# A change to a kernel

A Trainium2 kernel in raw Bass. Each change is traced through the code before it is run; then its result is given, and at the end why.

## The inputs

From the reference program:

~~~python
kernel_name = 'mk_flamingo_gated_d1_seqx_r2_9a1a53'
~~~

The reference program's inputs, by name, type and shape:

~~~text
x: float32 [8, 512, 512]
ctx_1024: float32 [8, 512, 512]
g_xattn: float32 [1]
g_ffn: float32 [1]
L0_xattn_w_sim: float32 [1536]
L0_xattn_b_sim: float32 [1]
L0_xattn_W_qv: float32 [2048, 512]
L0_xattn_b_qv: float32 [512]
L0_ffn_Wq: float32 [512, 512]
L0_ffn_Wk: float32 [512, 512]
L0_ffn_Ws: float32 [512, 40]
L0_ffn_Wd: float32 [512, 40]
L0_ffn_Wv: float32 [5, 512, 64]
L0_ffn_Wo: float32 [5, 64, 512]
~~~

## The kernel

This version passes the check below. Parts that the changes do not touch are left out, as marked.

~~~python
from contextlib import ExitStack
import concourse.bass as bass
from concourse import mybir
F32 = mybir.dt.float32
F32R = mybir.dt.float32r
I32 = mybir.dt.int32
BF16 = mybir.dt.bfloat16
ALU = mybir.AluOpType
ACT = mybir.ActivationFunctionType
AX_X = mybir.AxisListType.X
P = 128
EPS = 1e-5
PASSES = ((0, 0), (0, 1), (1, 0))
def mean_rstd(dve, stats, size, mean, work, rstd, done, count):
# ... lines 15 to 17 left out
        for instruction in instructions:
# ... lines 19 to 21 left out
    by_kind = stats.rearrange("p t k -> p k t")
    group(dve.tensor_tensor(both, by_kind[:, 1:3], by_kind[:, 4:6], ALU.add),
          dve.tensor_tensor(diff, by_kind[:, 1], by_kind[:, 4], ALU.subtract))
    group(dve.tensor_scalar(mean, both[:, 0], 0.5, None, ALU.mult),
          dve.tensor_scalar(var, both[:, 1], 1.0 / size, EPS, ALU.mult, ALU.add),
          dve.tensor_tensor(diff, diff, diff, ALU.mult))
    group(dve.scalar_tensor_tensor(var, diff, 0.25, var, ALU.mult, ALU.add))
    group(dve.tensor_scalar(guess.bitcast(I32), var.bitcast(I32), 1, None, ALU.logical_shift_right))
    group(dve.tensor_scalar(rstd.bitcast(I32), guess.bitcast(I32), -1.0, float(0x5F3759DF), ALU.mult, ALU.add))
    for _ in range(3):
        group(dve.tensor_tensor(guess, rstd, rstd, ALU.mult))
        group(dve.scalar_tensor_tensor(guess, guess, -0.5, var, ALU.mult, ALU.mult))
        group(dve.scalar_tensor_tensor(rstd, guess, 1.5, rstd, ALU.add, ALU.mult))
ROOT_STEPS = 17
def cross_attention(nc, x, ctx, ctx_t, g_xattn, w_sim, w_sim_cols, b_sim, w_qv, b_qv, x1):
    B, T, D = x.shape
    NT, ND = T // P, D // P
    SLOTS = 4
    W_CHUNKS = 2 * ND
    CHUNKS = NT + ND + NT
    assert W_CHUNKS % SLOTS == 0 and CHUNKS % SLOTS == 0 and NT == SLOTS == ND
    with ExitStack() as mem:
        def sb(name, shape, dt=F32):
            return mem.enter_context(nc.sbuf_tensor(name, shape, dt))
        def sem(name):
            return mem.enter_context(nc.semaphore(name))
        ident = sb("ident", [P, P])
        ones = sb("ones", [P, P])
        w1_row = sb("w1_row", [P, D])
# ... lines 51 to 56 left out
        we_raw = sb("we_raw", [P, ND, D])
        wc_raw = sb("wc_raw", [P, ND, D])
        wh = sb("wh", [P, 2, ND, D], F32R)
        weh = sb("weh", [P, 2, ND, D], F32R)
        wec = sb("wec", [P, 2, ND, D], F32R)
        stage = sb("stage", [P, SLOTS, D])
        x_sb = sb("x_sb", [P, NT, D])
        e_sb = sb("e_sb", [P, 2, D])
        e_t = sb("e_t", [P, ND, T])
        e_t2 = sb("e_t2", [P, 2, ND, T], F32R)
        es_t2 = sb("es_t2", [P, 2, ND, T], F32R)
        a_t2 = es_t2
# ... lines 69 to 74 stand in the diff
        stats = sb("stats", [P, NT, 6])
        mean = sb("mean", [P, NT])
        work = sb("work", [P, 5, NT])
        rstd = sb("rstd", [P, NT])
        ew1 = sb("ew1", [P, NT])
        nmax = sb("nmax", [P, NT])
        den = sb("den", [P, NT])
        rden = sb("rden", [P, NT])
        mtot = sb("mtot", [P, NT])
        pmax = sb("pmax", [P, 1])
        gmax = sb("gmax", [1, 1])
        ngmax = sb("ngmax", [P, 1])
        bexp = sb("bexp", [P, NT])
        bsum = sb("bsum", [P, 1])
        rtot = sb("rtot", [P, 1])
        batt = sb("batt", [P, NT])
# ... lines 91 to 94 left out
        ps_t = mem.enter_context(nc.psum_tensor("ps_t", [P, 4, P], F32))
        ps_b = mem.enter_context(nc.psum_tensor("ps_b", [P, T], F32))
# ... lines 97 to 100 left out
        bias_ready = sem("bias_ready")
        slot_loaded = [sem(f"slot_loaded{s}") for s in range(SLOTS)]
        x_loaded = sem("x_loaded")
        x1_stored = sem("x1_stored")
        hi_cast = sem("hi_cast")
        lo_taken = sem("lo_taken")
        stats_done = sem("stats_done")
        newton = sem("newton")
        e_ready = sem("e_ready")
        ew1_ready = sem("ew1_ready")
        et_ps = sem("et_ps")
        et_copied = sem("et_copied")
# ... lines 113 to 119 stand in the diff
        rden_ready = sem("rden_ready")
        a_ready = sem("a_ready")
        at_ps = sem("at_ps")
        at_hi = sem("at_hi")
        at_lo = sem("at_lo")
        ht_ps = sem("ht_ps")
        ht_hi = sem("ht_hi")
        ht_lo = sem("ht_lo")
        eh_ready = sem("eh_ready")
        eh_hi = sem("eh_hi")
        eh_lo = sem("eh_lo")
        b_dve = sem("b_dve")
        b_pe = sem("b_pe")
        bexp_ready = sem("bexp_ready")
        hc_ready = sem("hc_ready")
        wec_ready = sem("wec_ready")
        wec_hi = sem("wec_hi")
        wec_lo = sem("wec_lo")
# ... lines 138 to 147 left out
        def slot_wait(eng, b, n):
            turn = n // SLOTS + 1 if b is None else b * (CHUNKS // SLOTS) + (W_CHUNKS + n) // SLOTS + 1
            eng.wait_ge(slot_loaded[n % SLOTS], turn * 16)
        block = mem.enter_context(nc.Block())
        @block.sync
        def _(sp):
            sp.dma_start(gate_raw[:], g_xattn.partition_broadcast(P)).then_inc(const_loaded, 16)
            sp.dma_start(w_cols[:], w_sim_cols).then_inc(const_loaded, 16)
            sp.dma_start(w1_row[:], w_sim[0:D].partition_broadcast(P)).then_inc(const_loaded, 16)
            sp.dma_start(bsim_col[:], b_sim.partition_broadcast(P)).then_inc(const_loaded, 16)
            sp.dma_start(bias_row[:], b_qv.partition_broadcast(P)).then_inc(const_loaded, 16)
            def load_weights():
                for n in range(W_CHUNKS):
                    if n >= SLOTS:
                        sp.wait_ge(lo_taken, n - SLOTS + 1)
                    sp.dma_start(stage[:, n % SLOTS, :], w_blocks[1 + n // ND, :, n % ND, :]).then_inc(
                        slot_loaded[n % SLOTS], 16)
                sp.dma_start(we_raw[:], w_blocks[0]).then_inc(wraw_loaded, 16)
                sp.dma_start(wc_raw[:], w_blocks[3]).then_inc(wraw_loaded, 16)
            def load_sequence(b):
                for t in range(NT):
                    sp.wait_ge(lo_taken, b * 2 * ND + W_CHUNKS - NT + t + 1)
                    sp.dma_start(stage[:, t, :], of(x_dram, b)[:, t, :]).then_inc(slot_loaded[t], 16)
                for k in range(ND):
                    sp.wait_ge(e_ready, b * NT + k + 1)
                    sp.dma_start(stage[:, k, :], of(ct_dram, b)[:, k, :]).then_inc(slot_loaded[k], 16)
                for t in range(NT):
                    sp.wait_ge(lo_taken, W_CHUNKS + b * 2 * ND + t + 1)
                    sp.dma_start(stage[:, t, :], of(c_dram, b)[:, t, :]).then_inc(slot_loaded[t], 16)
# ... lines 177 to 185 left out
            with sp.Fori(0, B - 1) as b:
                load_sequence(b + 1)
                store(b)
                sp.wait_ge(x1_stored, (b + 1) * NT * 16)
                load_residual(b + 1)
            store(B - 1)
            sp.wait_ge(x1_stored, B * NT * 16)
        @block.gpsimd
        def _(pool):
            pool.memset(ident[:], 0.0).then_inc(ident_ready, 1)
            pool.memset(ones[:], 1.0).then_inc(ident_ready, 1)
# ... lines 197 to 223 stand in the diff
            act.activation(gate[:], gate_raw[:], ACT.Tanh).then_inc(gate_ready, 1)
            def cast_chunk(b, n, slot_n, dst):
                slot_wait(act, b, slot_n)
# ... lines 227 to 236 stand in the diff
                for n in range(2 * ND):
                    dst = c_t2[:, :, n, :] if n < ND else c_2[:, :, n - ND, :]
                    cast_chunk(b, n, NT + n, dst)
            def softmax_exp(b, t):
                act.wait_ge(nmax_ready, b * NT + t + 1)
                if t >= 2:
                    act.wait_ge(at_ps, b * NT + t - 1)
                act.activation(a_sb[:, t % 2, :], ps_s[:, t % 2, :], ACT.Exp, bias=nmax[:, t:t + 1],
                               accum_out=den[:, t:t + 1]).then_inc(a_exp, 1)
# ... lines 246 to 303 stand in the diff
                    nmax_ready, 1)
            def normalise(b, t):
                dve.wait_ge(a_exp, b * NT + t + 1)
                dve.reciprocal(rden[:, t:t + 1], den[:, t:t + 1]).then_inc(rden_ready, 1)
                dve.wait_ge(rden_ready, b * NT + t + 1)
                dve.tensor_scalar(a_sb[:, t % 2, :], a_sb[:, t % 2, :], rden[:, t:t + 1], None,
                                  ALU.mult).then_inc(a_ready, 1)
            def probs_lo(b, t):
# ... lines 312 to 382 stand in the diff
            pe.wait_ge(ident_ready, 3)
            def product(out, left, right, start, stop):
                n = 0
                for k in range(ND):
                    for l, r in PASSES:
                        n += 1
                        last = pe.matmul(out, left(l, k), right(r, k), start=start and n == 1,
                                         stop=stop and n == ND * len(PASSES))
                return last
            def turn_e(b, t):
                pe.wait_ge(e_ready, b * NT + t + 1)
                if t:
                    pe.wait_ge(et_copied, b * NT + t)
                for k in range(ND):
                    last = pe.transpose(ps_t[:, k, :], e_sb[:, t % 2, k * P:(k + 1) * P], ident[:])
                last.then_inc(et_ps, 1)
            def scores(b, t):
                if t == 0:
                    pe.wait_ge(es_lo, b * ND + ND)
                    pe.wait_ge(lo_taken, W_CHUNKS + b * 2 * ND + ND)
                if t >= 2:
                    pe.wait_ge(a_exp, b * NT + t - 1)
                product(ps_s[:, t % 2, :], lambda l, k: es_t2[:, l, k, t * P:(t + 1) * P],
                        lambda r, k: c_t2[:, r, k, :], True, True).then_inc(s_ready, 1)
            def turn_a(b, t):
                pe.wait_ge(a_ready, b * NT + t + 1)
                if t == 0:
                    pe.wait_ge(et_copied, b * NT + NT)
                else:
                    pe.wait_ge(at_lo, b * NT + t)
                for k in range(NT):
                    last = pe.transpose(ps_t[:, k, :], a_sb[:, t % 2, k * P:(k + 1) * P], ident[:])
                last.then_inc(at_ps, 1)
            def attend(b, k):
                if k == 0:
                    pe.wait_ge(at_lo, b * NT + NT)
                    pe.wait_ge(lo_taken, W_CHUNKS + b * 2 * ND + 2 * ND)
                if k >= 2:
                    pe.wait_ge(ht_lo, b * ND + k - 1)
                product(ps_h[:, k % 2, :], lambda l, j: c_2[:, l, j, k * P:(k + 1) * P],
                        lambda r, j: a_t2[:, r, j, :], True, True).then_inc(ht_ps, 1)
            def row_weights(b, step):
                if step == 0:
                    pe.wait_ge(b_dve, b * 6 + 2)
                    pe.transpose(ps_b[0:1, 0:P], pmax[:], ident[:]).then_inc(b_pe, 1)
                elif step == 1:
                    pe.wait_ge(b_dve, b * 6 + 3)
                    pe.matmul(ps_b[:, 0:1], ones[0:1, :], gmax[:], start=True, stop=True).then_inc(b_pe, 1)
                elif step == 2:
                    pe.wait_ge(bexp_ready, b + 1)
                    pe.matmul(ps_b[:, 0:1], ones[:], bsum[:], start=True, stop=True).then_inc(b_pe, 1)
                else:
                    pe.wait_ge(b_dve, b * 6 + 6)
                    for t in range(NT):
                        last = pe.matmul(ps_b[:, t * P:(t + 1) * P], batt[:, t:t + 1].broadcast_to([P, P]), ident[:],
                                         start=True, stop=True)
                    last.then_inc(b_pe, 1)
            def feats(b, t, part):
# ... lines 441 to 457 stand in the diff
                    scores(b, t)
# ... lines 459 to 478 stand in the diff
                        feats(b, t, part)
            for t in range(NT):
                turn_e(0, t)
            with pe.Fori(0, B - 1) as b:
                mid(b)
                feats_first(b, True)
                feats_last(b)
            mid(B - 1)
            feats_first(B - 1, False)
            feats_last(B - 1)
def expert_attention(nc, x1, g_ffn, wq, wk, w_vsd, wo, out):
    B, T, D = x1.shape
    NT, ND = T // P, D // P
    H, DH = 8, 64
# ... lines 493 to 496 left out
    STEPS = H * NT
    KZ = -(-NV // P)
    REST = NV - (KZ - 1) * P
    SCALE = float(DH) ** -0.5
    SLOTS = NT
    W_CHUNKS = 3 * ND + KZ
# ... lines 503 to 506 left out
    PAIR = 2 * NT
    LAST = PAIR * (PAIRS - 1) + TURN_O_AT
    PARTS = 2
    VALUE_AT = [None, 2, 6, 10, 15, 19, 23, 26]
    NORMALISE_AT = PAIR * (PAIRS - 1) - 4
    GATES_AT = PAIR * PAIRS + 1
    def shared(front):
        plan = [[] for _ in range(LAST + 1)]
        for p in range(PAIRS):
            plan[PAIR * p + TURN_O_AT].append(("turn_o", p, 0))
        for p in range(1, PAIRS):
            for part in range(PARTS):
                plan[PAIR * (p - 1) + LAG + part].append(("q", p, part))
                plan[PAIR * (p - 1) + LAG + PARTS + part].append(("k", p, part))
        if front:
            at = PAIR * (PAIRS - 1)
# ... lines 523 to 525 left out
            for part in range(PARTS):
                plan[at + 2 * NT + part].append(("q", 0, part))
                plan[at + 2 * NT + PARTS + part].append(("k", 0, part))
# ... lines 529 to 542 left out
    def bank_of(what, front, ahead):
        return (AHEAD.index(what) if ahead else len(AHEAD) + uses(front).index(what)) % RING
    with ExitStack() as mem:
        def sb(name, shape, dt=F32):
            return mem.enter_context(nc.sbuf_tensor(name, shape, dt))
        def sem(name):
            return mem.enter_context(nc.semaphore(name + "_2"))
# ... lines 550 to 557 left out
        stage = sb("stage_2", [P, SLOTS, D])
# ... lines 559 to 581 left out
        stats = sb("stats_2", [P, NT, 6])
        mean = sb("mean_2", [P, NT])
        work = sb("work_2", [P, 5, NT])
        rstd = sb("rstd_2", [P, NT])
        nmax = sb("nmax_2", [P, STEPS])
# ... lines 587 to 595 left out
        slot_loaded = [sem(f"slot_loaded{s}") for s in range(SLOTS)]
        xres_loaded = sem("xres_loaded")
        out_stored = sem("out_stored")
        hi_cast = sem("hi_cast")
        lo_taken = sem("lo_taken")
        stats_done = sem("stats_done")
# ... lines 602 to 622 left out
        s_ready = sem("s_ready")
# ... lines 624 to 645 left out
        def weight_chunk(n):
            k = n % ND
            rows = REST if n == W_CHUNKS - 1 else P
            src, dst = ((w_vsd, wx2), (wq, wq2), (wk, wk2), (wo, wo2))[n // ND]
            return src[k * P:k * P + rows, :], stage[0:rows, n % SLOTS, 0:src.shape[1]], dst[0:rows, :, k, :]
        def tile_slot(t):
            return (W_CHUNKS + t) % SLOTS
        def wait_chunk(eng, n):
            eng.wait_ge(slot_loaded[n % SLOTS], (n // SLOTS + 1) * 16)
        def wait_tile(eng, b, t):
            eng.wait_ge(slot_loaded[tile_slot(t)], b * 16 + ((W_CHUNKS + t) // SLOTS + 1) * 16)
# ... lines 657 to 665 stand in the diff
            sp.dma_start(gate_raw[:], g_ffn.partition_broadcast(P)).then_inc(const_loaded, 16)
            for n in range(W_CHUNKS):
                if n >= SLOTS:
                    sp.wait_ge(lo_taken, n - SLOTS + 1)
                src, raw, _ = weight_chunk(n)
                sp.dma_start(raw, src).then_inc(slot_loaded[n % SLOTS], 16)
            def load_tiles(b, ahead):
                for t in range(NT):
                    if ahead:
                        sp.wait_ge(lo_taken, W_CHUNKS - SLOTS + t + 1)
                    else:
                        sp.wait_ge(yt_ps, b * NT - NT + t + 1)
                    sp.dma_start(stage[:, tile_slot(t), :], of(x1_dram, b)[:, t, :]).then_inc(
# ... lines 679 to 703 left out
            with sp.Fori(0, B - 1) as b:
                sequence(b, True)
            sequence(B - 1, False)
            sp.wait_ge(out_stored, B * NT * 16)
        def mix_head(eng, b, h):
# ... lines 709 to 712 left out
            eng.wait_ge(attn_ready, b * PAIRS + p + 1)
            eng.wait_ge(coef_ready, b * H + h + 1)
            if h:
                eng.wait_ge(z_steps, count)
            eng.tensor_tensor(into, attn[:, p % 2, :, a, :].unsqueeze(2).broadcast_to([P, NT, E, DH]),
                              coef[:, h, :, :].unsqueeze(3).broadcast_to([P, NT, E, DH]), ALU.mult).then_inc(z_steps, 1)
            if h:
                eng.wait_ge(z_steps, count + 1)
                eng.tensor_tensor(zv, zv, z_tmp[:], ALU.add).then_inc(z_steps, 1)
        POOL_HEADS = H // 2
        @block.gpsimd
        def _(pool):
# ... lines 725 to 733 left out
            for n in range(W_CHUNKS):
                _, raw, dst = weight_chunk(n)
                pool.wait_ge(hi_cast, n + 1)
                pool.tensor_tensor(dst[:, 1], raw, dst[:, 0].bitcast(F32),
                                   ALU.subtract).then_inc(lo_taken, 1)
            def mix_values(b, h, ahead):
# ... lines 740 to 744 left out
                if h < POOL_HEADS and ahead:
# ... lines 746 to 749 left out
                for e in range(E):
                    into = v_tmp[:] if e else acc
                    pool.tensor_tensor(into, xv[:, :, e, :],
                                       pick[:, 0, :, h, e:e + 1].broadcast_to([P, NT, DH]), ALU.mult).then_inc(v_steps, 1)
                    pool.wait_ge(v_steps, count + (2 * e if e else 1))
                    if e:
                        pool.tensor_tensor(acc, acc, v_tmp[:], ALU.add).then_inc(v_steps, 1)
                        pool.wait_ge(v_steps, count + 2 * e + 1)
                pool.wait_ge(v_hi, b * H + h + 1)
                pool.tensor_tensor(v_st[:, h % 4, :, 1, :], acc, v_st[:, h % 4, :, 0, :].bitcast(F32),
                                   ALU.subtract).then_inc(v_steps, 1)
# ... lines 761 to 770 left out
            with pool.Fori(0, B - 1) as b:
                sequence(b, True)
            sequence(B - 1, False)
        @block.scalar
        def _(act):
            act.wait_ge(const_loaded, 16)
            act.activation(gate[:], gate_raw[:], ACT.Tanh).then_inc(gate_ready, 1)
            for n in range(W_CHUNKS):
                _, raw, dst = weight_chunk(n)
                wait_chunk(act, n)
                if n == W_CHUNKS - 1:
                    act.wait_ge(ident_ready, 4)
                act.activation(dst[:, 0], raw, ACT.Copy).then_inc(hi_cast, 1)
            def scores_exp(b, n):
                act.wait_ge(nmax_ready, b * STEPS + n + 1)
                if n >= 2:
                    act.wait_ge(pt_ps, b * STEPS + n - 1)
                act.activation(probs[:, n % 2, :], ps_s[:, n % 2, :], ACT.Exp, bias=nmax[:, n:n + 1],
                               accum_out=den[:, n // NT, n % NT:n % NT + 1]).then_inc(p_exp, 1)
            def probs_hi(b, n):
                h, t = n // NT, n % NT
                act.wait_ge(pt_ps, b * STEPS + n + 1)
                if t == 0 and h >= 2:
                    act.wait_ge(o_ps, b * H + h - 1)
                act.activation(pt2[:, h % 2, 0, :, t * P:(t + 1) * P], ps_p[:, n % 2], ACT.Copy).then_inc(pt_hi, 1)
            def value_hi(b, h, ahead):
                act.wait_ge(v_steps, b * H * 2 * E + (h + 1) * 2 * E - 1)
                act.activation(v_st[:, h % 4, :, 0, :], v_acc[:, h % 2], ACT.Copy).then_inc(v_hi, 1)
            def part_hi(b, what, front, ahead):
                name, n = what
                bank = bank_of(what, front, ahead)
                ps = ps_r[:, bank, :]
                if name == "turn_y":
                    act.wait_ge(yt_ps, b * NT + n + 1)
                    if n == 0 and not ahead:
                        act.wait_ge(k_ps, b * PAIRS)
                    act.activation(y_t2[:, 0, :, n * P:(n + 1) * P], ps.rearrange("p (k t) -> p k t", k=ND),
                                   ACT.Copy).then_inc(yt_hi, 1)
                elif name == "experts":
                    act.wait_ge(ex_ps, b * NT + n + 1)
                    if n == 0 and not ahead:
                        act.wait_ge(v_steps, b * H * 2 * E)
                        act.wait_ge(pick_ready, b)
                    act.activation(logits[:, :, n * H:(n + 1) * H, :],
                                   ps[:, NV:NV + 2 * NL].rearrange("p (s h e) -> p s h e", s=2, h=H),
                                   ACT.Copy).then_inc(logits_ready, 1)
                    act.activation(xv[:, n], ps[:, 0:NV].rearrange("p (e k) -> p e k", e=E),
# ... lines 818 to 830 stand in the diff
                elif name == "turn_o":
                    act.wait_ge(to_ps, b * PAIRS + n + 1)
                    if n >= 2:
                        act.wait_ge(z_steps, b * (2 * H - 1) + 4 * (n - 1) - 1)
                    act.activation(attn[:, n % 2], ps.rearrange("p (t a k) -> p t a k", t=NT, a=2),
                                   ACT.Copy).then_inc(attn_ready, 1)
            def out_half(b, h):
                act.wait_ge(o_ps, b * H + h + 1)
                if h:
                    act.wait_ge(o_ready, b * H + h)
                act.activation(o_tmp[DH:P, :], ps_o[0:DH, :], ACT.Copy).then_inc(o_half, 1)
            def gates_exp(b):
                act.wait_ge(logits_ready, b * NT + NT)
                act.activation(sig[:], logits[:, 0], ACT.Exp, scale=-1.0).then_inc(sig_exp, 1)
            def sequence(b, front):
                for n in range(LAST + 2):
                    if 0 <= n - LAG < STEPS:
                        probs_hi(b, n - LAG)
                    if n < STEPS:
# ... lines 850 to 859 left out
                for k in range(KZ):
                    act.wait_ge(zt_ps, b * KZ + k + 1)
                    act.activation(z_t2[:, 0, k, :], ps_r[:, bank_of(("turn_z", k), front, False), :],
                                   ACT.Copy).then_inc(zt_hi, 1)
# ... lines 864 to 870 left out
            with act.Fori(0, B - 1) as b:
                sequence(b, True)
            sequence(B - 1, False)
        @block.vector
        def _(dve):
            def normalise(b):
                for t in range(NT):
                    wait_tile(dve, b, t)
                    dve.bn_stats(stats[:, t, :], stage[:, tile_slot(t), :]).then_inc(stats_done, 1)
                dve.wait_ge(stats_done, b * NT + NT)
                mean_rstd(dve, stats[:], D, mean[:], work[:], rstd[:], newton, b * ROOT_STEPS)
                for t in range(NT):
                    tile = stage[:, tile_slot(t), :]
                    dve.tensor_scalar(tile, tile, mean[:, t:t + 1], rstd[:, t:t + 1], ALU.subtract,
                                      ALU.mult).then_inc(y_ready, 1)
            def row_max(b, n):
                dve.wait_ge(s_ready, b * STEPS + n + 1)
                dve.tensor_reduce(nmax[:, n:n + 1], ps_s[:, n % 2, :], AX_X, ALU.max, negate=True).then_inc(nmax_ready, 1)
            def probs_lo(b, n):
                h, t = n // NT, n % NT
                dve.wait_ge(pt_hi, b * STEPS + n + 1)
                dve.tensor_tensor(pt2[:, h % 2, 1, :, t * P:(t + 1) * P], ps_p[:, n % 2],
                                  pt2[:, h % 2, 0, :, t * P:(t + 1) * P].bitcast(F32), ALU.subtract).then_inc(pt_lo, 1)
            def part_lo(b, what, front, ahead):
                name, n = what
                bank = bank_of(what, front, ahead)
                ps = ps_r[:, bank, :]
                if name == "turn_y":
                    cols = slice(n * P, (n + 1) * P)
                    dve.wait_ge(yt_hi, b * NT + n + 1)
                    dve.tensor_tensor(y_t2[:, 1, :, cols], ps.rearrange("p (k t) -> p k t", k=ND),
                                      y_t2[:, 0, :, cols].bitcast(F32), ALU.subtract).then_inc(yt_lo, 1)
                elif name == "q":
                    for a in range(2):
                        own, _ = heads_rows(a)
                        dve.wait_ge(q_hi, b * H + 2 * n + a + 1)
                        dve.scalar_tensor_tensor(q_st[own, n % 2, a, 1, :], ps[own, :], SCALE,
                                                 q_st[own, n % 2, a, 0, :].bitcast(F32), ALU.mult,
                                                 ALU.subtract).then_inc(q_lo, 1)
                elif name == "k":
                    for a in range(2):
                        own, other = heads_rows(a)
                        dve.wait_ge(k_hi, b * H + 2 * n + a + 1)
                        dve.tensor_tensor(k_st[other, n % 2, a, :], ps[own, :], k_st[own, n % 2, a, :].bitcast(F32),
                                          ALU.subtract).then_inc(k_lo, 1)
            def out_sum(b, h):
# ... lines 917 to 920 left out
                dve.tensor_tensor(o_t[own, h // 2 % 2, :], ps_o[DH:P, :], o_tmp[DH:P, :], ALU.add).then_inc(o_ready, 1)
            def coefficients(b, h):
                dve.wait_ge(p_exp, b * STEPS + NT * h + NT)
                dve.reciprocal(rden[:, h, :], den[:, h, :]).then_inc(rden_ready, 1)
                dve.wait_ge(rden_ready, b * H + h + 1)
                dve.tensor_tensor(coef[:, h], pick[:, 1, :, h, :], rden[:, h, :].unsqueeze(2).broadcast_to([P, NT, E]),
                                  ALU.mult).then_inc(coef_ready, 1)
            def route(b, ahead):
# ... lines 929 to 952 left out
                dve.tensor_tensor(flat[:, 0], flat[:, 0], sig[:], ALU.mult).then_inc(pick_ready, 1)
            ROUTE_STEPS = 13
            def sequence(b, front):
# ... lines 956 to 973 left out
                for k in range(KZ):
                    bank = bank_of(("turn_z", k), front, False)
                    dve.wait_ge(zt_hi, b * KZ + k + 1)
                    dve.tensor_tensor(z_t2[:, 1, k, :], ps_r[:, bank, :], z_t2[:, 0, k, :].bitcast(F32),
                                      ALU.subtract).then_inc(zt_lo, 1)
                dve.wait_ge(xres_loaded, b * 16 + 16)
                dve.wait_ge(gate_ready, 1)
                for t in range(NT):
                    bank = bank_of(("result", t), front, False)
                    dve.wait_ge(res_ps, b * NT + t + 1)
                    dve.scalar_tensor_tensor(x_res[:, t, :], ps_r[:, bank, :], gate[:, 0:1], x_res[:, t, :],
                                             ALU.mult, ALU.add).then_inc(out_ready, 1)
# ... lines 986 to 994 left out
        def _(pe):
            pe.wait_ge(ident_ready, 6)
            def product(out, left, right, tiles):
                every = [(k, l, r) for k in range(tiles) for l, r in PASSES]
                for n, (k, l, r) in enumerate(every):
                    last = pe.matmul(out, left(l, k), right(r, k), start=n == 0, stop=n == len(every) - 1)
                return last
# ... lines 1002 to 1021 left out
            def wait_bank(b, what, front, ahead):
# ... lines 1023 to 1027 left out
                order = uses(front)
# ... lines 1029 to 1035 left out
            def shared_part(b, what, front, ahead):
                name, n, part = what
                own = 0 if ahead else owner(b, what[:2])
                ps = ps_r[:, bank_of(what[:2], front, ahead), :]
                if part == 0:
                    wait_bank(b, what[:2], front, ahead)
# ... lines 1042 to 1046 left out
                elif name == "experts":
                    pe.wait_ge(yt_lo, own * NT + n + 1)
                    if n == 0 and ahead:
                        pe.wait_ge(lo_taken, W_CHUNKS)
# ... lines 1051 to 1069 left out
            def scores(b, n):
# ... lines 1071 to 1076 left out
                if n >= 2:
                    pe.wait_ge(p_exp, b * STEPS + n - 1)
# ... lines 1079 to 1081 left out
                last.then_inc(s_ready, 1)
            def turn_probs(b, n):
                pe.wait_ge(p_exp, b * STEPS + n + 1)
                if n >= 2:
                    pe.wait_ge(pt_lo, b * STEPS + n - 1)
# ... lines 1087 to 1089 left out
            def values(b, h, k):
                if k == 0:
                    pe.wait_ge(pt_lo, b * STEPS + NT * h + NT)
# ... lines 1093 to 1135 left out
def kernel(x, ctx_1024, g_xattn, g_ffn, L0_xattn_w_sim, L0_xattn_b_sim, L0_xattn_W_qv, L0_xattn_b_qv,
# ... lines 1137 to 1142 left out
    D = x.shape[2]
# ... lines 1144 to 1167 left out
    x1 = nc.dram_tensor("x1_dram", x.shape, F32, kind="Internal").ap()
# ... lines 1169 to 1171 left out
~~~

## The check

Each version is built for the chip and then run in the instruction-level simulator with its race detector on. The run must end, and the outputs must be finite and agree with the reference within bounds. A version can fail by a data race, a semaphore race, a deadlock, NaN or inf, wrong values, a read of memory that it has not written, or a refusal by the build. The simulator fills memory that was never written with NaN and refuses most reads of bytes that still belong to an earlier tile. The race detector takes semaphore waits and drains, with what follows from them, as order. Queue order serves between TensorE's matmuls and transposes, except in the row-tile case below; on another engine it does not order a compute instruction's write after an earlier compute instruction's read, whatever the distance. It also counts as data races, when nothing orders them, two engines on one PSUM bank and 32-partition quadrant, reads included; two matmuls from different row tiles of one tiling mode into one bank and quadrant; and two Pool instructions in which different Q7 cores both read or both write the same 16 partitions, the cores being counted from each operand's start partition. A wait on an engine's compute instruction covers its earlier compute instructions. Most reads of SBUF or PSUM bytes last written under another tensor's name are refused, padding included.

## Change 1, to the kernel above

~~~diff
--- before.py
+++ after.py
@@ -69,6 +69,7 @@
         c_t2 = sb("c_t2", [P, 2, ND, T], F32R)
         c_2 = sb("c_2", [P, 2, NT, D], F32R)
         a_sb = sb("a_sb", [P, 2, T])
+        junk = a_sb
         h_t2 = sb("h_t2", [P, 2, ND, T], F32R)
         eh_t2 = sb("eh_t2", [P, 2, ND, T], F32R)
         tmp = sb("tmp", [P, ND, T])
@@ -113,7 +114,8 @@
         es_ready = sem("es_ready")
         es_hi = sem("es_hi")
         es_lo = sem("es_lo")
-        et2_ready = sem("et2_ready")
+        et_hi = sem("et_hi")
+        et_lo = sem("et_lo")
         s_ready = sem("s_ready")
         nmax_ready = sem("nmax_ready")
         a_exp = sem("a_exp")
@@ -197,27 +199,38 @@
             pool.wait_ge(ident_ready, 2)
             pool.affine_select(out=ident[:], in_=ident[:], compare_op=ALU.not_equal, fill=1.0, base=0,
                                pattern=[[-1, P]], channel_multiplier=1).then_inc(ident_ready, 1)
-            def take_lo(b, n, cast, dst):
-                pool.wait_ge(hi_cast, cast + 1)
-                pool.tensor_tensor(dst[:, 1], stage[:, n % SLOTS, :], dst[:, 0].bitcast(F32),
-                                   ALU.subtract).then_inc(lo_taken, 1)
-            def split_sequence(b):
+            def low(dst, of_what):
+                return pool.tensor_tensor(dst[:, 1], of_what, dst[:, 0].bitcast(F32), ALU.subtract)
+            def front(b):
+                for k in range(ND):
+                    pool.wait_ge(es_hi, b * ND + k + 1)
+                    low(es_t2[:, :, k, :], tmp[:, k, :]).then_inc(es_lo, 1)
                 for n in range(2 * ND):
                     dst = c_t2[:, :, n, :] if n < ND else c_2[:, :, n - ND, :]
-                    take_lo(b, n, W_CHUNKS + b * 2 * ND + n, dst)
-            def residual(b):
+                    pool.wait_ge(hi_cast, W_CHUNKS + b * 2 * ND + n + 1)
+                    low(dst, stage[:, n % SLOTS, :]).then_inc(lo_taken, 1)
+            def mid(b):
+                for k in range(ND):
+                    pool.wait_ge(et_hi, b * ND + k + 1)
+                    low(e_t2[:, :, k, :], e_t[:, k, :]).then_inc(et_lo, 1)
                 pool.wait_ge(x_loaded, b * 16 + 16)
                 pool.wait_ge(bias_ready, 1)
                 pool.tensor_tensor(x_sb[:], x_sb[:], bias_row[:].unsqueeze(1).broadcast_to([P, NT, D]),
                                    ALU.add).then_inc(xb_ready, 1)
+                for k in range(ND):
+                    pool.wait_ge(eh_hi, b * ND + k + 1)
+                    low(eh_t2[:, :, k, :], tmp[:, k, :]).then_inc(eh_lo, 1)
+                for k in range(ND):
+                    pool.wait_ge(wec_hi, b * ND + k + 1)
+                    low(wec[:, :, k, :], tmp[:, k, :]).then_inc(wec_lo, 1)
             for n in range(W_CHUNKS):
-                take_lo(None, n, n, (wh if n < ND else weh)[:, :, n % ND, :])
-            split_sequence(0)
+                pool.wait_ge(hi_cast, n + 1)
+                low((wh if n < ND else weh)[:, :, n % ND, :], stage[:, n % SLOTS, :]).then_inc(lo_taken, 1)
+            front(0)
             with pool.Fori(0, B - 1) as b:
-                residual(b)
-                pool.wait_ge(ht_ps, b * ND + ND)
-                split_sequence(b + 1)
-            residual(B - 1)
+                mid(b)
+                front(b + 1)
+            mid(B - 1)
         @block.scalar
         def _(act):
             act.wait_ge(const_loaded, 5 * 16)
@@ -227,10 +240,12 @@
                 act.activation(dst[:, 0], stage[:, slot_n % SLOTS, :], ACT.Copy).then_inc(hi_cast, 1)
             for n in range(W_CHUNKS):
                 cast_chunk(None, n, n, (wh if n < ND else weh)[:, :, n % ND, :])
-            def front(b):
-                for t in range(NT):
-                    act.wait_ge(et_ps, b * NT + t + 1)
-                    act.activation(e_t[:, :, t * P:(t + 1) * P], ps_t[:], ACT.Copy).then_inc(et_copied, 1)
+            def copy_e(b, t):
+                act.wait_ge(et_ps, b * NT + t + 1)
+                act.activation(e_t[:, :, t * P:(t + 1) * P], ps_t[:], ACT.Copy).then_inc(et_copied, 1)
+            def front_rest(b):
+                for t in range(2, NT):
+                    copy_e(b, t)
                 for k in range(ND):
                     act.wait_ge(es_ready, b * ND + k + 1)
                     act.activation(es_t2[:, 0, k, :], tmp[:, k, :], ACT.Copy).then_inc(es_hi, 1)
@@ -246,58 +261,66 @@
             def probs_hi(b, t):
                 act.wait_ge(at_ps, b * NT + t + 1)
                 act.activation(a_t2[:, 0, :, t * P:(t + 1) * P], ps_t[:], ACT.Copy).then_inc(at_hi, 1)
-            def mid(b):
+            def mid(b, front):
                 for t in range(NT):
                     softmax_exp(b, t)
                     if t >= 1:
                         probs_hi(b, t - 1)
+                    act.activation(e_t2[:, 0, t, :], e_t[:, t, :], ACT.Copy).then_inc(et_hi, 1)
                 probs_hi(b, NT - 1)
-                act.wait_ge(b_dve, b * 6 + 4)
-                act.activation(bexp[:], mtot[:], ACT.Exp, bias=ngmax[:, 0:1],
-                               accum_out=bsum[:, 0:1]).then_inc(bexp_ready, 1)
                 for k in range(ND):
                     act.wait_ge(ht_ps, b * ND + k + 1)
                     act.activation(h_t2[:, 0, k, :], ps_h[:, k % 2, :], ACT.Copy).then_inc(ht_hi, 1)
                     act.wait_ge(eh_ready, b * ND + k + 1)
                     act.activation(eh_t2[:, 0, k, :], tmp[:, k, :], ACT.Copy).then_inc(eh_hi, 1)
+                    if k == 1:
+                        act.wait_ge(b_dve, b * 6 + 4)
+                        act.activation(bexp[:], mtot[:], ACT.Exp, bias=ngmax[:, 0:1],
+                                       accum_out=bsum[:, 0:1]).then_inc(bexp_ready, 1)
+                if front:
+                    copy_e(b + 1, 0)
+                    copy_e(b + 1, 1)
                 for k in range(ND):
                     act.wait_ge(wec_ready, b * ND + k + 1)
                     act.activation(wec[:, 0, k, :], tmp[:, k, :], ACT.Copy).then_inc(wec_hi, 1)
-            front(0)
+            copy_e(0, 0)
+            copy_e(0, 1)
+            front_rest(0)
             with act.Fori(0, B - 1) as b:
-                mid(b)
-                front(b + 1)
-            mid(B - 1)
+                mid(b, True)
+                front_rest(b + 1)
+            mid(B - 1, False)
         @block.vector
         def _(dve):
             dve.wait_ge(gate_ready, 1)
             dve.tensor_scalar(bias_row[:], bias_row[:], gate[:, 0:1], None, ALU.mult).then_inc(bias_ready, 1)
-            def front(b):
-                for t in range(NT):
-                    slot_wait(dve, b, t)
-                    dve.bn_stats(stats[:, t, :], stage[:, t, :]).then_inc(stats_done, 1)
+            def row_stats(b, t):
+                slot_wait(dve, b, t)
+                dve.bn_stats(stats[:, t, :], stage[:, t, :]).then_inc(stats_done, 1)
+            def root(b):
                 dve.wait_ge(stats_done, b * NT + NT)
                 mean_rstd(dve, stats[:], D, mean[:], work[:], rstd[:], newton, b * ROOT_STEPS)
-                for t in range(NT):
-                    if t >= 2:
-                        dve.wait_ge(et_ps, b * NT + t - 1)
-                        dve.wait_ge(ew1_ready, b * (NT + 1) + t - 1)
-                    dve.tensor_scalar(e_sb[:, t % 2, :], stage[:, t, :], mean[:, t:t + 1], rstd[:, t:t + 1],
-                                      ALU.subtract, ALU.mult).then_inc(e_ready, 1)
-                    dve.wait_ge(e_ready, b * NT + t + 1)
-                    dve.tensor_tensor_reduce(out=tmp[:, t, :], in0=e_sb[:, t % 2, :], in1=w1_row[:], scale=1.0,
-                                             scalar=0.0, op0=ALU.mult, op1=ALU.add,
-                                             accum_out=ew1[:, t:t + 1]).then_inc(ew1_ready, 1)
+            def normalise_x(b, t):
+                if t >= 2:
+                    dve.wait_ge(et_ps, b * NT + t - 1)
+                    dve.wait_ge(ew1_ready, b * (NT + 1) + t - 1)
+                dve.tensor_scalar(e_sb[:, t % 2, :], stage[:, t, :], mean[:, t:t + 1], rstd[:, t:t + 1],
+                                  ALU.subtract, ALU.mult).then_inc(e_ready, 1)
+                dve.wait_ge(e_ready, b * NT + t + 1)
+                dve.tensor_tensor_reduce(out=junk[:, t % 2, :], in0=e_sb[:, t % 2, :], in1=w1_row[:], scale=1.0,
+                                         scalar=0.0, op0=ALU.mult, op1=ALU.add,
+                                         accum_out=ew1[:, t:t + 1]).then_inc(ew1_ready, 1)
+            def front_rest(b, ahead):
+                for t in range(2, NT):
+                    normalise_x(b, t)
                 dve.wait_ge(ew1_ready, b * (NT + 1) + NT)
                 dve.tensor_scalar(ew1[:], ew1[:], bsim_col[:, 0:1], None, ALU.add).then_inc(ew1_ready, 1)
                 dve.wait_ge(et_copied, b * NT + NT)
                 for k in range(ND):
+                    if not ahead:
+                        dve.wait_ge(wec_lo, b * ND - ND + k + 1)
                     dve.tensor_scalar(tmp[:, k, :], e_t[:, k, :], w3_col[:, k:k + 1], w2_col[:, k:k + 1],
                                       ALU.mult, ALU.add).then_inc(es_ready, 1)
-                for k in range(ND):
-                    dve.wait_ge(es_hi, b * ND + k + 1)
-                    dve.tensor_tensor(es_t2[:, 1, k, :], tmp[:, k, :], es_t2[:, 0, k, :].bitcast(F32),
-                                      ALU.subtract).then_inc(es_lo, 1)
             def row_max(b, t):
                 dve.wait_ge(s_ready, b * NT + t + 1)
                 dve.tensor_reduce(nmax[:, t:t + 1], ps_s[:, t % 2, :], AX_X, ALU.max, negate=True).then_inc(
@@ -312,71 +335,73 @@
                 dve.wait_ge(at_hi, b * NT + t + 1)
                 dve.tensor_tensor(a_t2[:, 1, :, t * P:(t + 1) * P], ps_t[:],
                                   a_t2[:, 0, :, t * P:(t + 1) * P].bitcast(F32), ALU.subtract).then_inc(at_lo, 1)
-            def mid(b):
+            def mid(b, front):
                 for t in range(NT):
                     row_max(b, t)
                     if t >= 1:
                         normalise(b, t - 1)
                     if t >= 2:
                         probs_lo(b, t - 2)
+                    if front:
+                        row_stats(b + 1, t)
                 normalise(b, NT - 1)
                 probs_lo(b, NT - 2)
                 dve.wait_ge(nmax_ready, b * NT + NT)
                 dve.scalar_tensor_tensor(mtot[:], nmax[:], -1.0, ew1[:], ALU.mult, ALU.add).then_inc(b_dve, 1)
+                probs_lo(b, NT - 1)
                 dve.wait_ge(b_dve, b * 6 + 1)
                 dve.reduce_max(pmax[:], mtot[:], AX_X).then_inc(b_dve, 1)
-                probs_lo(b, NT - 1)
-                dve.wait_ge(b_pe, b * 4 + 1)
-                dve.tensor_reduce(gmax[:], ps_b[0:1, 0:P], AX_X, ALU.max, negate=True).then_inc(b_dve, 1)
-                dve.tensor_copy(e_t2[:, 0], e_t[:]).then_inc(et2_ready, 1)
-                dve.wait_ge(et2_ready, b * 2 + 1)
-                dve.tensor_tensor(e_t2[:, 1], e_t[:], e_t2[:, 0].bitcast(F32), ALU.subtract).then_inc(et2_ready, 1)
-                dve.wait_ge(b_pe, b * 4 + 2)
-                dve.tensor_copy(ngmax[:], ps_b[:, 0:1]).then_inc(b_dve, 1)
-                dve.wait_ge(b_pe, b * 4 + 3)
-                dve.reciprocal(rtot[:], ps_b[:, 0:1]).then_inc(b_dve, 1)
-                dve.wait_ge(b_dve, b * 6 + 5)
-                dve.tensor_scalar(batt[:], bexp[:], rtot[:, 0:1], None, ALU.mult).then_inc(b_dve, 1)
-                def h_parts(k):
+                if front:
+                    root(b + 1)
+                    normalise_x(b + 1, 0)
+                    normalise_x(b + 1, 1)
+                for k in range(ND):
                     dve.wait_ge(ht_hi, b * ND + k + 1)
                     dve.tensor_tensor(tmp[:, k, :], ps_h[:, k % 2, :], e_t[:, k, :], ALU.mult).then_inc(eh_ready, 1)
                     dve.tensor_tensor(h_t2[:, 1, k, :], ps_h[:, k % 2, :], h_t2[:, 0, k, :].bitcast(F32),
                                       ALU.subtract).then_inc(ht_lo, 1)
-                def eh_low(k):
-                    dve.wait_ge(eh_hi, b * ND + k + 1)
-                    dve.tensor_tensor(eh_t2[:, 1, k, :], tmp[:, k, :], eh_t2[:, 0, k, :].bitcast(F32),
-                                      ALU.subtract).then_inc(eh_lo, 1)
-                for k in range(ND):
-                    h_parts(k)
-                    if k >= 1:
-                        eh_low(k - 1)
-                eh_low(ND - 1)
+                    if k == 0:
+                        dve.wait_ge(b_pe, b * 4 + 1)
+                        dve.tensor_reduce(gmax[:], ps_b[0:1, 0:P], AX_X, ALU.max, negate=True).then_inc(b_dve, 1)
+                    elif k == 1:
+                        dve.wait_ge(b_pe, b * 4 + 2)
+                        dve.tensor_copy(ngmax[:], ps_b[:, 0:1]).then_inc(b_dve, 1)
+                    elif k == 2:
+                        dve.wait_ge(b_pe, b * 4 + 3)
+                        dve.reciprocal(rtot[:], ps_b[:, 0:1]).then_inc(b_dve, 1)
+                        dve.wait_ge(b_dve, b * 6 + 5)
+                        dve.tensor_scalar(batt[:], bexp[:], rtot[:, 0:1], None, ALU.mult).then_inc(b_dve, 1)
                 dve.wait_ge(b_pe, b * 4 + 4)
-                dve.wait_ge(eh_lo, b * ND + ND)
-                for k in range(ND):
-                    dve.tensor_tensor_reduce(out=tmp[:, k, :], in0=e_t[:, k, :], in1=ps_b[:], scale=1.0, scalar=0.0,
+                if front:
+                    dve.wait_ge(ew1_ready, (b + 1) * (NT + 1) + 2)
+                for k in range(ND):
+                    if k >= 2:
+                        dve.wait_ge(hc_ready, b * ND + k - 1)
+                    dve.tensor_tensor_reduce(out=junk[:, k % 2, :], in0=e_t[:, k, :], in1=ps_b[:], scale=1.0, scalar=0.0,
                                              op0=ALU.mult, op1=ALU.add, accum_out=hc[:, k:k + 1]).then_inc(hc_ready, 1)
                 dve.wait_ge(wraw_loaded, 2 * 16)
                 for k in range(ND):
                     dve.wait_ge(hc_ready, b * ND + k + 1)
+                    dve.wait_ge(eh_lo, b * ND + k + 1)
                     dve.scalar_tensor_tensor(tmp[:, k, :], wc_raw[:, k, :], hc[:, k:k + 1], we_raw[:, k, :],
                                              ALU.mult, ALU.add).then_inc(wec_ready, 1)
-                for k in range(ND):
-                    dve.wait_ge(wec_hi, b * ND + k + 1)
-                    dve.tensor_tensor(wec[:, 1, k, :], tmp[:, k, :], wec[:, 0, k, :].bitcast(F32),
-                                      ALU.subtract).then_inc(wec_lo, 1)
             def tail(b):
                 dve.wait_ge(xb_ready, b + 1)
                 for t in range(NT):
                     dve.wait_ge(feat_ps, b * NT + t + 1)
                     dve.scalar_tensor_tensor(x_sb[:, t, :], ps_f[:, t % 2, :], gate[:, 0:1], x_sb[:, t, :],
                                              ALU.mult, ALU.add).then_inc(x1_ready, 1)
-            front(0)
+            for t in range(NT):
+                row_stats(0, t)
+            root(0)
+            normalise_x(0, 0)
+            normalise_x(0, 1)
+            front_rest(0, True)
             with dve.Fori(0, B - 1) as b:
-                mid(b)
-                front(b + 1)
+                mid(b, True)
+                front_rest(b + 1, False)
                 tail(b)
-            mid(B - 1)
+            mid(B - 1, False)
             tail(B - 1)
         @block.tensor
         def _(pe):
@@ -441,17 +466,17 @@
                 out = ps_f[:, t % 2, :]
                 cols = slice(t * P, (t + 1) * P)
                 if part == 0:
-                    pe.wait_ge(wec_lo, b * ND + ND)
-                    pe.wait_ge(et2_ready, b * 2 + 2)
                     if t >= 2:
                         pe.wait_ge(x1_ready, b * NT + t - 1)
-                    product(out, lambda l, k: e_t2[:, l, k, cols], lambda r, k: wec[:, r, k, :], True, False)
+                    pe.wait_ge(ht_lo, b * ND + ND)
+                    product(out, lambda l, k: h_t2[:, l, k, cols], lambda r, k: wh[:, r, k, :], True, False)
                 elif part == 1:
-                    pe.wait_ge(ht_lo, b * ND + ND)
-                    product(out, lambda l, k: h_t2[:, l, k, cols], lambda r, k: wh[:, r, k, :], False, False)
+                    pe.wait_ge(eh_lo, b * ND + ND)
+                    product(out, lambda l, k: eh_t2[:, l, k, cols], lambda r, k: weh[:, r, k, :], False, False)
                 else:
-                    pe.wait_ge(eh_lo, b * ND + ND)
-                    product(out, lambda l, k: eh_t2[:, l, k, cols], lambda r, k: weh[:, r, k, :], False,
+                    pe.wait_ge(wec_lo, b * ND + ND)
+                    pe.wait_ge(et_lo, b * ND + ND)
+                    product(out, lambda l, k: e_t2[:, l, k, cols], lambda r, k: wec[:, r, k, :], False,
                             True).then_inc(feat_ps, 1)
             def mid(b):
                 for t in range(NT):
@@ -459,20 +484,17 @@
                     if t >= 1:
                         turn_a(b, t - 1)
                 turn_a(b, NT - 1)
-                row_weights(b, 0)
-                attend(b, 0)
-                row_weights(b, 1)
-                row_weights(b, 2)
-                attend(b, 1)
-                row_weights(b, 3)
-                attend(b, 2)
-                attend(b, 3)
-            def feats_first(b, turn):
-                order = [(0, 0), (1, 0), (0, 1), (0, 2), (1, 1), (1, 2)]
-                for n, (t, part) in enumerate(order):
+                for k in range(ND):
+                    attend(b, k)
+                    row_weights(b, k)
+            def feats_first(b, front):
+                if front:
+                    turn_e(b + 1, 0)
+                    turn_e(b + 1, 1)
+                for n, (t, part) in enumerate([(0, 0), (1, 0), (0, 1), (1, 1), (0, 2), (1, 2)]):
                     feats(b, t, part)
-                    if turn and n >= 2:
-                        turn_e(b + 1, n - 2)
+                    if front and n in (2, 3):
+                        turn_e(b + 1, n)
             def feats_last(b):
                 for t in range(2, NT):
                     for part in range(3):
@@ -657,9 +679,6 @@
         def heads_rows(a):
             own = slice(a * DH, a * DH + DH)
             return own, slice(DH - a * DH, P - a * DH)
-        def wait_pair_slot(eng, b, p, ahead):
-            if not ahead:
-                eng.wait_ge(s_ready, b * STEPS + PAIR * (p - 1))
         block = mem.enter_context(nc.Block())
         @block.sync
         def _(sp):
@@ -818,13 +837,11 @@
                                    ACT.Copy).then_inc(xv_ready, 1)
                 elif name == "q":
                     act.wait_ge(q_ps, b * PAIRS + n + 1)
-                    wait_pair_slot(act, b, n, ahead)
                     for a in range(2):
                         own, _ = heads_rows(a)
                         act.activation(q_st[own, n % 2, a, 0, :], ps[own, :], ACT.Copy, scale=SCALE).then_inc(q_hi, 1)
                 elif name == "k":
                     act.wait_ge(k_ps, b * PAIRS + n + 1)
-                    wait_pair_slot(act, b, n, ahead)
                     for a in range(2):
                         own, _ = heads_rows(a)
                         act.activation(k_st[own, n % 2, a, :], ps[own, :], ACT.Copy).then_inc(k_hi, 1)
~~~

### Trace

1. The hunks in order.
   - Memory: `junk = a_sb` is a new Python name for the same tensor.
   - Semaphores: `et2_ready` is replaced by `et_hi` and `et_lo`.
   - Pool: takes over the low parts of `es_t2`, `e_t2`, `eh_t2` and `wec`. It loses `wait_ge(ht_ps, ...)`.
   - ACT: gets `copy_e` and `front_rest`, casts `e_t2[:, 0]`, moves `bexp` into k == 1, and runs `copy_e(b + 1, 0)` and `copy_e(b + 1, 1)` inside `mid(b)`.
   - DVE: `row_stats`, `root` and `normalise_x` of b+1 move into `mid(b)`. The scratch outputs move from `tmp` to `junk`.
   - PE: `feats` parts are reordered, `row_weights` follows each `attend`, and `turn_e(b + 1, 0)` and `turn_e(b + 1, 1)` open `feats_first`.
   - Second kernel: `wait_pair_slot` is removed.

2. Is `junk` safe against the probabilities? Before `normalise_x(b+1, 0)` DVE passes `dve.wait_ge(at_hi, b * NT + t + 1)` with t = 3. ACT reached that after `at_ps` = 4b+4, so all four `turn_a` reads of `a_sb` are complete. The next `softmax_exp(b+1, 0)` waits on `nmax_ready` from `row_max(b+1, 0)`, a DVE instruction later than every junk write. Within DVE, t = 2 waits for `ew1_ready` = 5b+1, the hc loop waits for `ew1_ready` = 5(b+1)+2 under `front`, and k = 2, 3 wait for `hc_ready` = 4b+1, 4b+2. The name underneath stays `a_sb`, with shape [P, 2, T] and T = D. That use is ordered.

3. `tmp`, with three users. The es write of b+1 waits for `wec_lo` = 4b+k+1. The eh write follows `ht_hi`, which goes back to PE work after `scores(b, 0)`, and that waited for `es_lo` = 4b+4. The wec write waits for `eh_lo` = 4b+k+1. Pool waited for the matching `_hi` before each low, so ACT's read is included too.

4. `es_t2`/`a_t2` and `c_t2`/`c_2` after Pool's lost `ht_ps` wait. Pool's `front(b+1)` begins with `es_hi` = 4(b+1)+1. ACT increments that only after its `mid(b)`, which waited for `ht_ps` = 4b+4. The removed wait is therefore implied.

5. Do the row-weight steps deadlock?
   - PE runs attend 0, rw0 (`b_dve` 6b+2), attend 1, rw1 (`b_dve` 6b+3), attend 2 (`ht_lo` 4b+1), rw2 (`bexp_ready` b+1), attend 3 (`ht_lo` 4b+2), rw3 (`b_dve` 6b+6).
   - DVE at k = 0 supplies eh, `ht_lo` and gmax. At k = 1 it waits for `b_pe` 4b+2 and gives `b_dve` 6b+4. ACT at k = 1 then does `bexp`. DVE at k = 2 needs `ht_hi` 4b+3, from attend 2, and `b_pe` 4b+3, from rw2. Then `rtot` and `batt` give 6b+5 and 6b+6.
   - Every need has an earlier supplier, so there is no cycle.

6. Loads and stage slots. `row_stats(b+1, t)` waits for turn 3(b+1)+3 of slot t. Its DMA needs `lo_taken` = 8 + 8b + 4 + t + 1, which Pool's `front(b)` supplies. The ct chunks wait for `e_ready` and the c chunks for `lo_taken`. SP's `store(b)` needs `tail(b)`, which follows `front_rest(b+1)`. That needs `turn_e(b+1, 3)`, which sits in `feats_first(b)`, before `feats_last(b)`. No cycle appears; the body of `store` is left out.

7. `ew1`, `mean`, `stats`, `ps_t`. `mtot` reads `ew1`, and DVE waits `b_dve` = 6b+1 before `normalise_x(b+1, 0)` rewrites it. `mean` was read under `e_ready` = 4b+4, which was waited on. `turn_e(b+1, 0)` overwrites `ps_t`; PE already passed `at_lo` = 4b+4 in `attend(b, 0)`, so both readers are finished.

8. `e_t` is a single buffer, `e_t = sb("e_t", [P, ND, T])`. Who still reads batch b when `copy_e(b + 1, 0)` writes `e_t[:, :, 0:128]`? The readers in `mid(b)` are ACT's `e_t2` cast, Pool's `low(e_t2[:, :, k, :], e_t[:, k, :])`, DVE's `ps_h[:, k % 2, :], e_t[:, k, :]`, and DVE's hc loop with `in0=e_t[:, k, :], in1=ps_b[:]`.

9. Trace b = 0 with `front` true. The hc loop starts after `dve.wait_ge(b_pe, b * 4 + 4)`, which is rw3. After rw3 PE goes straight to `turn_e(1, 0)`. Its only wait is `e_ready` >= 5, met by `normalise_x(1, 0)`, which DVE issued before the h loop. `et_ps` becomes 5.
   ACT has passed `ht_ps` 4 and `eh_ready` 4 and runs `copy_e(1, 0)`, whose one wait is `act.wait_ge(et_ps, b * NT + t + 1)`, that is 5. It then writes `e_t[:, :, 0:128]`. The four hc reads cover all 512 columns of `e_t`, including those.

10. Can any edge order these? The latest DVE events that ACT knows of are `eh_ready` 4, and, through PE, `b_dve` 6 and `e_ready` 5. All come before the hc loop on DVE. ACT has no wait on `hc_ready`. Its next wait, on `wec_ready`, does follow hc but comes after both copies. In the other direction DVE waits on neither `et_ps` nor `et_copied` of batch 1 until `front_rest(1)`. So the hc reads and the ACT write are unordered, for t = 0 and equally for `copy_e(1, 1)` on columns 128:256. In the old order ACT's `front(b+1)` came after the `wec_ready` waits, which closed this.

11. Does Pool's read of `e_t` suffer too? ACT and PE learn of `et_lo` only through `pe.wait_ge(et_lo, b * ND + ND)` in part 2, later than `turn_e(1, 0)`. The last ACT waits, `eh_ready` and `ht_ps`, involve no Pool work after `front(b)`. That pair is unordered as well, although in time Pool probably finishes first.

12. Remaining places. Part 2 of `feats` now waits for `wec_lo` and `et_lo`, parts 0 and 1 for `ht_lo` and `eh_lo`, and start and stop flags match the new order. `e_t2[:, 0]` is rewritten after `nmax_ready` of the new batch, which follows PE's `feats_last`. The new Pool operands are all SBUF and start at partition 0.

13. The removed `wait_pair_slot`: pair p reuses the slot of pair p-2, whose last score is step 8(p-1)-1. The q and k products for p are planned from 8(p-1)+LAG on, later in PE's queue. The Trainium skill's TensorE page says matmuls complete in program order, so `q_ps` and `k_ps` would imply those scores. The PE sequence body is left out.

14. Weighing: the `e_t` conflict needs one pass through the loop with `front` true, so B of at least 2, which `Fori(0, B - 1)` implies. It is missing on every schedule, since no semaphore path joins the hc reads to the ACT copies. Wrong values could follow if a copy overtakes a read, but the race is the first thing met. The forecast is a data race on `e_t` between ACT's `copy_e(b + 1, 0)` and DVE's hc reductions, with Pool's low read as a second unordered pair.

Verdict before the run: it fails with a data race (chance of passing: 4 in 100).

### Result

The version failed with a data race.

~~~text
RaceCondition: Single-core race (core 0)
WRITE(e_t) without proper synchronization with prior op READ(e_t) which is Pool instruction #29, but this WRITE is only synchronized with Pool instructions through #28.
Prior Instruction I-280 :  PL TensorTensor wait:S[et_hi]>=R[Pool_tmp_277] out=[dt.float32r@e_t2_set+2048:[[4096, 128], [1, 512]]] in=[dt.float32@e_t_set:[[2048, 128], [1, 512]], dt.float32@e_t2_set:[[4096, 128], [1, 512]]] op=AluOpType.subtract  update:S[et_lo]++1
Current Instruction I-519 : ACT Activation wait:S[et_ps]>=R[Activation_tmp_516] out=[dt.float32@e_t_set:[[2048, 128], [512, 4], [1, 128]]] in=[dt.float32@ps_t_set:[[512, 128], [1, 512]], 0, 1, 0] func=ActivationFunctionType.Copy  update:S[et_copied]++1
~~~

## Trying a fix

Step 11 found the reported pair: I-280 is Pool's first `low` on `e_t`, #29, while ACT's I-519, a `copy_e`, knows Pool only through #28. Step 10 gives the DVE pair. Before `copy_e(b + 1, 0)`, ACT needs batch b's four `et_lo` and four `hc_ready` counts.

~~~diff
--- before.py
+++ after.py
@@ -279,4 +279,6 @@
                                        accum_out=bsum[:, 0:1]).then_inc(bexp_ready, 1)
                 if front:
+                    act.wait_ge(et_lo, b * ND + ND)
+                    act.wait_ge(hc_ready, b * ND + ND)
                     copy_e(b + 1, 0)
                     copy_e(b + 1, 1)
~~~

The `et_lo` wait covers Pool's reads and, through `et_hi`, ACT's own casts; `hc_ready` covers DVE's eh and hc reads. The later copies inherit both. No cycle appears: `et_lo` needs only earlier casts, and hc needs `b_pe` from rw3, which comes before `turn_e(b + 1, 0)` on PE. Junk, `tmp` and the row-weight tiles recount as ordered. The remaining risk lies in left-out lines, mainly the second kernel's PE order. A pass is likely. Chance of passing: 86 in 100.

The patched version passed the check.

The run confirms that the two waits end the reported race and that no other fault follows in the check; the patched version was not run on a chip. Dropping either wait was not tested, but by the lines each orders a different reader. This is a cure. It gives up overlap: both copies wait for the hc reductions, and so do `turn_e(b + 1, 1)`, through `et_copied`, and the `feats` behind it. Moving the copies behind the `wec` casts would also order them.

## Why change 1 failed

The deciding rule is the check's: semaphore waits and drains, with what follows from them, are the order. In the passing kernel Pool did not read `e_t`, and ACT's `front(b+1)` followed the `wec_ready` waits, which cover DVE's earlier reads.

The Trainium skill's architecture page calls unsynchronised concurrent access to one memory a real hazard. On a chip (not run) Pool's k = 0 read likely finishes early, but hc reductions and copies become ready close together, so batch-b sums can read batch b+1 data.

The trace in hindsight. The forecast was right. Steps 8 to 10 found the early copy with its single wait, and step 11 the pair that the message names. Step 14 put the hc pair first and Pool's read second; the message reports Pool's. The hc pair is real by the printed lines, no run shows it, and the patched version closes it with `hc_ready`.

Step 11 is false in "only through `pe.wait_ge(et_lo, b * ND + ND)` in part 2": part 1's `eh_lo` wait at 4b+4 also covers Pool's earlier `et_lo` work, but it too comes after `turn_e(1, 0)`. ACT learns of that work from its `wec_ready` waits as well, through DVE's `eh_lo` waits, but only after both copies, so the finding stands. Its "Pool probably finishes first" is a guess. Step 1 is too wide on `normalise_x`: only t = 0 and 1 of b+1 move into `mid(b)`, and t = 2 and 3 stay in `front_rest`. The reported copy after a Pool read in `mid` shows that the loop ran. Steps 6 and 13 rested partly on left-out bodies; the later pass supports their finding no fault there.

To carry over. When a write to a single buffer for the next batch is moved earlier, or a reader is moved to another engine, list every reader of the old batch and find for each a wait or a drain that orders it before that write.
